# A change to a kernel

A Trainium2 kernel in Tile. Each change is traced through the code before it is run; then its result is given, and at the end why.

## The inputs

From the reference program:

~~~python
kernel_name = 'mk_hybrid_d1_jaxref_r4_6a0e86'
~~~

The reference program's inputs, by name, type and shape:

~~~text
L0_attn_a_x: float32 [4, 1024, 256]
L0_attn_a_w_qkv: float32 [768, 256]
L0_attn_a_w_gated: float32 [256, 256]
L0_attn_a_w_proj: float32 [256, 256]
L0_attn_a_gn_weight: float32 [256]
L0_attn_a_gn_bias: float32 [256]
L0_attn_b_time_maa_x: float32 [256]
L0_attn_b_time_maa_wkvrg: float32 [5, 256]
L0_attn_b_tm_w1: float32 [256, 160]
L0_attn_b_tm_w2: float32 [5, 32, 256]
L0_attn_b_time_decay: float32 [256]
L0_attn_b_td_w1: float32 [256, 64]
L0_attn_b_td_w2: float32 [64, 256]
L0_attn_b_time_faaaa: float32 [16, 16]
L0_attn_b_Wr: float32 [256, 256]
L0_attn_b_Wk: float32 [256, 256]
L0_attn_b_Wv: float32 [256, 256]
L0_attn_b_Wg: float32 [256, 256]
L0_attn_b_Wo: float32 [256, 256]
L0_attn_b_ln_w: float32 [256]
L0_attn_b_ln_b: float32 [256]
L0_ffn_Wg: float32 [8, 256]
L0_ffn_bg: float32 [8]
L0_ffn_w1: float32 [8, 512, 256]
L0_ffn_w2: float32 [8, 256, 256]
~~~

## The kernel

This version passes the check below. Parts that the changes do not touch are left out, as marked.

~~~python
from contextlib import ExitStack
import numpy as np
import concourse.bass as bass
import concourse.tile as tile
from concourse import mybir
from concourse.ap import dram_disjoint_views
from concourse._compat import with_exitstack
F32 = mybir.dt.float32
I32 = mybir.dt.int32
AF = mybir.ActivationFunctionType
ALU = mybir.AluOpType
AX = mybir.AxisListType
P = 128
B, T, C = 4, 1024, 256
KC = C // P
BLK = 512
NB = T // BLK
NT = BLK // P
H, D = 16, 16
GH = P // D
E = 8
DFF = 512
EPS = 1e-5
NEG = -3.0e38
GRP = 4
O_ID, O_CAUSAL, O_AVG, O_ONES, O_GAMMA = 0, 128, 256, 384, 512
O_HEAD = 768
O_PAR = O_HEAD + GH
O_KEY = O_PAR + 2
O_TRI = O_KEY + E
O_ALL = O_TRI + P
O_STEP = O_ALL + P
NTT = B * T // P
O_CHAIN = O_STEP + NTT
O_NUM = O_CHAIN + NTT * E
NSL = 2 * NTT + E - 1
N_CONST = O_NUM + NSL
V_GNW, V_GNB, V_MAAX, V_MAA, V_DECAY, V_U, V_LNW, V_LNB = 0, 1, 2, 3, 8, 9, 10, 11
N_VEC = 12
@with_exitstack
def hybrid_kernel(
    ctx: ExitStack,
    tc: tile.TileContext,
    x: bass.AP,
    rope: bass.AP,
    consts: bass.AP,
    vecs: bass.AP,
    w_qkv: bass.AP,
# ... lines 49 to 59 left out
    router: bass.AP,
    router_b: bass.AP,
    w1: bass.AP,
    w2: bass.AP,
    out: bass.AP,
):
    nc = tc.nc
    mm = nc.tensor.matmul
    keep = ctx.enter_context(tc.tile_pool(name="keep", bufs=1))
    small = ctx.enter_context(tc.tile_pool(name="small", bufs=4))
    ps = ctx.enter_context(tc.tile_pool(name="ps", bufs=4, space=bass.MemoryType.PSUM))
    ps2 = ctx.enter_context(tc.tile_pool(name="ps2", bufs=2, space=bass.MemoryType.PSUM))
    ps3 = ctx.enter_context(tc.tile_pool(name="ps3", bufs=2, space=bass.MemoryType.PSUM))
    def bank(pool, shape, name, tag):
        t = pool.tile([P, 512], F32, name=name, tag=tag)
        n = int(np.prod(shape[1:]))
        if len(shape) == 2:
            return t[:, :n]
        return t[:, :n].rearrange("p (a b) -> p a b", b=shape[2])
    def psum(shape, name):
        return bank(ps, shape, name, "mm")
    cst = keep.tile([P, N_CONST], F32, name="cst")
    nc.sync.dma_start(out=cst, in_=consts)
    res = {}
    def load_x(b):
        for k in range(NB):
            r = keep.tile([P, NT, C], F32, name=f"res{b}_{k}", tag=f"res{b}_{k}")
            nc.sync.dma_start(
                out=r, in_=x[b, k * BLK : (k + 1) * BLK, :].rearrange("(i p) c -> p i c", p=P)
            )
            res[b, k] = r
    load_x(0)
    vec = keep.tile([P, KC, N_VEC], F32, name="vec")
    nc.sync.dma_start(out=vec, in_=vecs.rearrange("p (k n) -> p k n", k=KC))
    ident = cst[:, O_ID : O_ID + P]
    causal = cst[:, O_CAUSAL : O_CAUSAL + P]
    avg = cst[:, O_AVG : O_AVG + P]
    ones = cst[:, O_ONES : O_ONES + P]
    gamma = cst[:, O_GAMMA : O_GAMMA + 2 * P].rearrange("p (g c) -> p g c", g=KC)
    heads = cst[:, O_HEAD : O_HEAD + GH]
# ... lines 100 to 102 left out
    before = cst[:, O_TRI : O_TRI + P]
# ... lines 104 to 107 left out
    mhalf = keep.tile([P, 64], F32, name="mhalf")
    nc.gpsimd.memset(mhalf, -0.5)
    def weight(src, name, pool=keep):
        n = src.shape[1]
        t = pool.tile([P, KC, n], F32, name=name)
        nc.sync.dma_start(out=t, in_=src.rearrange("(k p) n -> p k n", p=P))
        return t
    def inv_sqrt(o, var, n, name, scale=1.0):
        t = small.tile([P, n], F32, name=name, tag=f"var{n}", bufs=2)
        nc.gpsimd.tensor_scalar(t, var, scale, EPS, ALU.mult, ALU.add)
        nc.gpsimd.tensor_tensor(o, t, mhalf[:, :n], ALU.pow)
    def norm_t(r, xT, off, work, who, bufs=2):
        xns = []
        mv = small.tile([P, NT, 2], F32, name=f"{who}mv", tag="mv")
        for i in range(NT):
            st = small.tile([P, 6], F32, name=f"{who}st", tag="st")
            nc.vector.bn_stats(st, r[:, i, :])
            nc.vector.bn_aggr(mv[:, i, :], st)
        rstd = small.tile([P, NT], F32, name=f"{who}rstd", tag="rstd")
        inv_sqrt(rstd, mv[:, :, 1], NT, f"{who}ve")
        tp = [psum([P, BLK], f"{who}tp{k}") for k in range(KC)]
        for i in range(NT):
            xn = work.tile([P, C], F32, name=f"{who}xn", tag=f"{who}xn", bufs=bufs)
            xns.append(xn)
            nc.vector.tensor_scalar(
                xn, r[:, i, :], mv[:, i, 0:1], rstd[:, i : i + 1], ALU.subtract, ALU.mult
            )
            for k in range(KC):
                nc.tensor.transpose(
                    tp[k][:, i * P : (i + 1) * P], xn[:, k * P : (k + 1) * P], ident
                )
        for k in range(KC):
            nc.scalar.copy(xT[:, k, off : off + BLK], tp[k])
        return xns
    def retention(b, pa, wqkv, wgate, wproj, tab):
        xT, gT = [], []
        for k in range(NB):
            t = pa.tile([P, KC, BLK], F32, name="a_xT", tag="a_xT", bufs=3)
            norm_t(res[b, k], t, 0, pa, "a_")
            xT.append(t)
            g = pa.tile([P, KC, BLK], F32, name="a_gT", tag="a_gT", bufs=2)
# ... lines 149 to 155 left out
        yT = pa.tile([P, KC, T], F32, name="a_yT", tag="a_yT", bufs=1)
        stats = small.tile([P, KC, NB, 6], F32, name="a_stats", tag="a_stats", bufs=2)
        state = None
        for ch in range(T // P):
# ... lines 160 to 169 left out
            v = pa.tile([P, C], F32, name="a_v", tag="a_v", bufs=2)
            nc.scalar.copy(v, vp)
            t1 = pa.tile([P, 2 * C], F32, name="a_t1", tag="a_t1", bufs=2)
            t2 = pa.tile([P, 2 * C], F32, name="a_t2", tag="a_t2", bufs=2)
            qk = pa.tile([P, 2 * C], F32, name="a_qk", tag="a_qk", bufs=2)
# ... lines 175 to 181 left out
            qT = pa.tile([P, KC, P], F32, name="a_qT", tag="a_qT", bufs=2)
            kE = pa.tile([P, KC, P], F32, name="a_kE", tag="a_kE", bufs=2)
            kO = pa.tile([P, KC, P], F32, name="a_kO", tag="a_kO", bufs=2)
# ... lines 185 to 188 left out
            for j in range(4):
# ... lines 190 to 195 left out
                pt = pa.tile([P, 4, P], F32, name="a_pt", tag="a_pt", bufs=5)
# ... lines 197 to 212 left out
            if ch < T // P - 1:
# ... lines 214 to 217 left out
                new = pa.tile([P, KC, P], F32, name="a_state", tag="a_state", bufs=2)
                if state is None:
                    nc.vector.tensor_mul(new, kv, gamma)
                else:
                    ssum = pa.tile([P, KC, P], F32, name="a_ssum", tag="a_ssum", bufs=2)
# ... lines 223 to 225 left out
            y = pa.tile([P, C], F32, name="a_y", tag="a_y", bufs=2)
# ... lines 227 to 231 left out
        mv = small.tile([P, KC, 2], F32, name="a_gmv", tag="a_gmv", bufs=2)
# ... lines 233 to 236 left out
        mp = psum([P, KC], "a_mp")
        mm(mp, lhsT=avg, rhs=mv[:, :, 0], start=True, stop=True)
        mean = small.tile([P, KC], F32, name="a_mean", tag="a_mean", bufs=2)
        nc.vector.tensor_copy(mean, mp)
        dev = small.tile([P, KC], F32, name="a_dev", tag="a_dev", bufs=2)
        nc.vector.tensor_sub(dev, mv[:, :, 0], mean)
        nc.vector.tensor_mul(dev, dev, dev)
        spread = small.tile([P, KC], F32, name="a_spread", tag="a_spread", bufs=2)
        nc.vector.tensor_add(spread, dev, mv[:, :, 1])
        vp = psum([P, KC], "a_varp")
        mm(vp, lhsT=avg, rhs=spread, start=True, stop=True)
        var = small.tile([P, KC], F32, name="a_var", tag="a_var", bufs=2)
        nc.vector.tensor_copy(var, vp)
        rstd = small.tile([P, KC], F32, name="a_rs", tag="a_rs", bufs=2)
        inv_sqrt(rstd, var, KC, "a_gve")
        scale = small.tile([P, KC], F32, name="a_scale", tag="a_scale", bufs=2)
        nc.vector.tensor_mul(scale, rstd, vec[:, :, V_GNW])
        for k in range(NB):
            oT = pa.tile([P, KC, BLK], F32, name="a_oT", tag="a_xT", bufs=3)
            for g in range(KC):
                yn = pa.tile([P, BLK], F32, name="a_yn", tag="a_t1", bufs=2)
# ... lines 258 to 265 left out
            project(oT, wproj, res[b, k], "a_")
    def project(zT, w, r, who):
        for i in range(0, NT, 2):
            op = psum([P, 2, C], f"{who}op")
            for n in range(2):
                for c in range(KC):
                    mm(op[:, n, :], lhsT=zT[:, c, (i + n) * P : (i + n + 1) * P], rhs=w[:, c, :],
                       start=(c == 0), stop=(c == KC - 1))
            nc.vector.tensor_add(r[:, i : i + 2, :], op, r[:, i : i + 2, :])
    def moe(pm, last):
        def sm(shape, name, dt=F32):
            return pm.tile(shape, dt, name=name, tag=name, bufs=1)
        xns = []
        logit = sm([P, NTT, E], "m_logit")
        for bk in range(B * NB):
            r = res[bk // NB, bk % NB]
            tT = pm.tile([P, KC, BLK], F32, name="m_tT", tag="m_tT", bufs=2)
            xns += norm_t(r, tT, 0, pm, "m_", 4 * NB * B)
            lp = psum([P, NT, E], "m_lp")
            for i in range(NT):
                for c in range(KC):
                    mm(lp[:, i, :], lhsT=tT[:, c, i * P : (i + 1) * P], rhs=wr[:, c, :],
                       start=(c == 0), stop=(c == KC - 1))
            nc.vector.tensor_add(
                logit[:, bk * NT : (bk + 1) * NT, :], lp,
                bias.unsqueeze(1).to_broadcast([P, NT, E]),
            )
        def wide(t):
            return t.unsqueeze(2).to_broadcast([P, NTT, E])
        tops, hots = [], []
# ... lines 296 to 311 left out
        both = sm([P, NTT, E], "m_both")
        nc.vector.tensor_add(both, hots[0], hots[1])
        rp = psum([P, NTT * E], "m_rank")
        mm(rp, lhsT=before, rhs=both.rearrange("p i e -> p (i e)"), start=True, stop=True)
        np_ = psum([P, NTT * E], "m_count")
        mm(np_, lhsT=every, rhs=both.rearrange("p i e -> p (i e)"), start=True, stop=True)
# ... lines 318 to 324 left out
        more = sm([P, E, NTT], "m_more")
# ... lines 326 to 328 left out
        tiles = sm([P, E], "m_tiles")
# ... lines 330 to 338 left out
        of = sm([P, NSL], "m_of")
# ... lines 340 to 351 left out
        at = []
# ... lines 353 to 375 left out
        p2 = sm([P, NTT], "m_p2")
# ... lines 377 to 379 left out
        def fetch(j):
            if j % GRP == 0:
                n = min(GRP, NSL - j)
                t = pm.tile([P, GRP, C], F32, name="m_xg", tag="m_xg", bufs=2)
# ... lines 384 to 393 left out
            xt[j] = pm.tile([P, KC, P], F32, name="m_xt", tag="m_xt", bufs=2)
            nc.scalar.copy(xt[j], tp)
        def up(j):
            hp = psum([P, DFF], "m_hp")
            for c in range(KC):
                mm(hp, lhsT=xt[j][:, c, :],
                   rhs=w1a[:, bass.ds(ev[j], 1), c, :].rearrange("p o n -> p (o n)"),
                   start=(c == 0), stop=(c == KC - 1))
            sg = pm.tile([P, C], F32, name="m_sg", tag="m_sg", bufs=2)
            nc.scalar.activation(sg, hp[:, 0:C], AF.Silu)
            act[j] = pm.tile([P, C], F32, name="m_a", tag="m_a", bufs=2)
            nc.vector.tensor_mul(act[j], hp[:, C : 2 * C], sg)
        def turn(j):
            tp = bank(ps3, [P, KC, P], "m_atp", "p3")
            for c in range(KC):
                nc.tensor.transpose(tp[:, c, :], act[j][:, c * P : (c + 1) * P], ident)
            aT[j] = pm.tile([P, KC, P], F32, name="m_aT", tag="m_aT", bufs=2)
            nc.vector.tensor_copy(aT[j], tp)
        def down(j):
# ... lines 413 to 417 left out
            if j % GRP == 0:
                yg[j // GRP] = pm.tile([P, GRP, C], F32, name="m_yg", tag="m_yg", bufs=2)
            t = yg[j // GRP]
            nc.scalar.copy(t[:, j % GRP, :], op)
            if j % GRP == GRP - 1 or j == NSL - 1:
# ... lines 423 to 426 left out
                )
        def expert(j):
            ev[j] = nc.tensor.value_load(ofi[0:1, j : j + 1], min_val=0, max_val=E - 1)
        with tc.manual_schedule(engines={mybir.EngineType.PE}):
# ... lines 431 to 443 left out
        for i in range(NTT):
            b, k = divmod(i // NT, NB)
            for n in range(2):
                y = pm.tile([P, C], F32, name="m_y", tag="m_y", bufs=6)
# ... lines 448 to 452 left out
                nc.vector.scalar_tensor_tensor(
                    r, y, share[n][:, i : i + 1], r, ALU.mult, ALU.add
                )
            if last and i % NT == NT - 1:
                store(b, k)
    def store(b, k):
        nc.sync.dma_start(
            out=out[b, k * BLK : (k + 1) * BLK, :].rearrange("(i p) c -> p i c", p=P),
            in_=res[b, k],
        )
    def rwkv(b, pw, w):
        carry = pw.tile([P, KC, D], F32, name="w_carry", tag="w_carry", bufs=2)
        prev = None
        for k in range(NB):
            r = res[b, k]
            xT = pw.tile([P, KC, BLK + 1], F32, name="w_xT", tag="w_xT", bufs=2)
            if k == 0:
                nc.gpsimd.memset(xT[:, :, 0:1], 0.0)
            else:
                nc.gpsimd.tensor_copy(xT[:, :, 0:1], prev[:, :, BLK : BLK + 1])
            prev = xT
            norm_t(r, xT, 1, pw, "w_")
            now = xT[:, :, 1 : BLK + 1]
            sx = pw.tile([P, KC, BLK], F32, name="w_sx", tag="w_sx", bufs=1)
            nc.vector.tensor_sub(sx, xT[:, :, 0:BLK], now)
            def half(name):
                return pw.tile([P, BLK], F32, name=name, tag="w_t", bufs=3)
            def full(name, bufs=1, n=BLK):
                return pw.tile([P, KC, n], F32, name=name, tag=name, bufs=bufs)
            def mixed():
                return pw.tile([P, KC, BLK], F32, name="w_xf", tag="w_xf", bufs=2)
            xx = mixed()
            for c in range(KC):
                nc.vector.scalar_tensor_tensor(
                    xx[:, c, :], sx[:, c, :], vec[:, c, V_MAAX : V_MAAX + 1], now[:, c, :],
                    ALU.mult, ALU.add,
                )
            m0 = pw.tile([P, BLK], F32, name="w_m0", tag="w_m0", bufs=1)
            m1 = pw.tile([32, BLK], F32, name="w_m1", tag="w_m1", bufs=1)
            for dst, lo, n in ((m0, 0, P), (m1, P, 32)):
                mp = psum([P, BLK], "w_mp")
                for c in range(KC):
                    mm(mp[:n, :], lhsT=w["tm_w1"][:, c, lo : lo + n], rhs=xx[:, c, :],
                       start=(c == 0), stop=(c == KC - 1))
                nc.scalar.activation(dst, mp[:n, :], AF.Tanh)
            def mix(f):
                xf = mixed()
                rows = slice(32 * f, 32 * f + 32) if f < 4 else slice(0, 32)
                a, m = (w["tm_w2a"], m0) if f < 4 else (w["tm_w2b"], m1)
                for c in range(KC):
                    dp = psum([P, BLK], "w_dp")
                    mm(dp, lhsT=a[rows, c * P : (c + 1) * P], rhs=m[rows, :], start=True, stop=True)
                    t = half("w_dm")
                    nc.vector.scalar_tensor_tensor(
                        t, dp, vec[:, c, V_MAA + f : V_MAA + f + 1], sx[:, c, :], ALU.add, ALU.mult
                    )
                    nc.gpsimd.tensor_add(xf[:, c, :], t, now[:, c, :])
                return xf
            def projected(xf, wt, n, emit):
                for m in range(n):
                    pp = psum([P, BLK], "w_pp")
                    for c in range(KC):
                        mm(pp, lhsT=wt[:, c, m * P : (m + 1) * P], rhs=xf[:, c, :],
                           start=(c == 0), stop=(c == KC - 1))
                    emit(m, pp)
            xf = mix(0)
            tp = psum([P, BLK], "w_twp")
            for c in range(KC):
                mm(tp[:64, :], lhsT=w["td_w1"][:, c, :], rhs=xf[:, c, :],
                   start=(c == 0), stop=(c == KC - 1))
            tw = half("w_tw")
            nc.scalar.activation(tw[:64, :], tp[:64, :], AF.Tanh)
            wT = full("w_wT", n=BLK + 1)
            nc.gpsimd.memset(wT[:, :, 0:1], 1.0)
            for m in range(KC):
                wp = psum([P, BLK], "w_wp")
                mm(wp, lhsT=w["td_w2"][:, m * P : (m + 1) * P], rhs=tw[:64, :],
                   start=True, stop=True)
                ew = half("w_ew")
                nc.scalar.activation(ew, wp, AF.Exp, bias=vec[:, m, V_DECAY : V_DECAY + 1])
                nc.scalar.activation(wT[:, m, 1 : BLK + 1], ew, AF.Exp, scale=-1.0)
            kT, vT, rT, gT = full("w_kT"), full("w_vT"), full("w_rT"), full("w_gT")
            projected(mix(1), w["k"], KC, lambda m, p: nc.scalar.copy(kT[:, m, :], p))
            projected(mix(2), w["v"], KC, lambda m, p: nc.scalar.copy(vT[:, m, :], p))
            projected(mix(3), w["r"], KC, lambda m, p: nc.scalar.copy(rT[:, m, :], p))
            projected(mix(4), w["g"], KC,
                      lambda m, p: nc.scalar.activation(gT[:, m, :], p, AF.Silu))
            y = pw.tile([P, NT, C], F32, name="w_y", tag="w_y", bufs=1)
            for g in range(KC):
                ruk = half("w_ruk")
                nc.vector.scalar_tensor_tensor(
                    ruk, kT[:, g, :], vec[:, g, V_U : V_U + 1], rT[:, g, :], ALU.mult, ALU.mult
                )
                cp = psum([P, BLK], "w_cp")
                mm(cp, lhsT=ones, rhs=ruk, start=True, stop=True)
                bonus = half("w_bonus")
                nc.vector.tensor_mul(bonus, cp, vT[:, g, :])
                yp = bank(ps3, [P, NT, P], "w_yp", "p3")
                for i in range(NT):
                    mm(yp[:, i, :], lhsT=bonus[:, i * P : (i + 1) * P], rhs=ident,
                       start=(i == 0), stop=False)
                for n in range(D):
                    vb = bank(ps2, [P, BLK], "w_vb", "p2")
                    mm(vb, lhsT=w["pick"][:, n, :], rhs=vT[:, g, :], start=True, stop=True)
                    a = w["a"][n % len(w["a"])]
                    nc.vector.tensor_mul(a[:, 1 : BLK + 1], vb, kT[:, g, :])
                    s = pw.tile([P, BLK + 1], F32, name="w_s", tag="w_s", bufs=2)
                    nc.vector.tensor_tensor_scan(
                        s, wT[:, g, :], a, 0.0 if k == 0 else carry[:, g, n : n + 1],
                        ALU.mult, ALU.add,
                    )
                    if k < NB - 1:
                        nc.gpsimd.tensor_copy(carry[:, g, n : n + 1], s[:, BLK : BLK + 1])
                    rs = pw.tile([P, BLK], F32, name="w_rs", tag="w_rs", bufs=2)
                    nc.vector.tensor_mul(rs, s[:, 0:BLK], rT[:, g, :])
                    for i in range(NT):
                        mm(yp[:, i, n::D], lhsT=rs[:, i * P : (i + 1) * P], rhs=heads,
                           start=False, stop=(n == D - 1 and i == NT - 1))
                nc.scalar.copy(y[:, :, g * P : (g + 1) * P], yp)
            NH = NT * H
            y3 = y.rearrange("p i (h v) -> p (i h) v", v=D)
            tot = small.tile([P, NH], F32, name="w_tot", tag="w_tot", bufs=2)
            nc.vector.tensor_reduce(tot, y3, AX.X, ALU.add)
            yc = pw.tile([P, NT, C], F32, name="w_yc", tag="w_yc", bufs=1)
            c3 = yc.rearrange("p i (h v) -> p (i h) v", v=D)
            nc.vector.scalar_tensor_tensor(
                c3, tot.unsqueeze(2).to_broadcast([P, NH, D]), -1.0 / D, y3, ALU.mult, ALU.add
            )
            nc.scalar.activation(y, yc, AF.Square)
            sq = small.tile([P, NH], F32, name="w_sq", tag="w_sq", bufs=2)
            nc.vector.tensor_reduce(sq, y3, AX.X, ALU.add)
            rstd = small.tile([P, NH], F32, name="w_rstd", tag="w_rstd", bufs=2)
            inv_sqrt(rstd, sq, NH, "w_ve2", 1.0 / D)
            nc.vector.tensor_mul(c3, c3, rstd.unsqueeze(2).to_broadcast([P, NH, D]))
            zT = mixed()
            for g in range(KC):
                tp = psum([P, BLK], "w_tpy")
                for i in range(NT):
                    nc.tensor.transpose(
                        tp[:, i * P : (i + 1) * P], yc[:, i, g * P : (g + 1) * P], ident
                    )
                t = half("w_yl")
                nc.scalar.activation(
                    t, tp, AF.Identity, scale=vec[:, g, V_LNW : V_LNW + 1],
                    bias=vec[:, g, V_LNB : V_LNB + 1],
                )
                nc.vector.tensor_mul(zT[:, g, :], t, gT[:, g, :])
            project(zT, w["o"], r, "w_")
    xg_all = tc.dram_tile([NSL * P, C], F32, name="xg_all")
    yg_all = tc.dram_tile([NSL * P, C], F32, name="yg_all")
    xg_views = dram_disjoint_views(xg_all, 2 * NTT)
    wr = weight(router, "wr")
    bias = keep.tile([P, E], F32, name="bias")
    nc.sync.dma_start(out=bias, in_=router_b.partition_broadcast(P))
    w1a = keep.tile([P, E, KC, DFF], F32, name="w1a")
    w2a = keep.tile([P, E, KC, C], F32, name="w2a")
    with tc.tile_pool(name="pa", bufs=1) as pa:
        wqkv = weight(w_qkv, "wqkv", pa)
        wgate = weight(w_gated, "wgate", pa)
        tab = pa.tile([P, T // P, 2, 2 * C], F32, name="tab")
        for h in range(4):
# ... lines 614 to 616 left out
            )
        wproj = weight(w_proj, "wproj", pa)
        for b in range(1, B):
            load_x(b)
        for e in range(E):
            nc.sync.dma_start(out=w1a[:, e, :, :], in_=w1[e].rearrange("(k p) n -> p k n", p=P))
            nc.sync.dma_start(out=w2a[:, e, :, :], in_=w2[e].rearrange("(k p) n -> p k n", p=P))
        zero = pa.tile([P, GRP, C], F32, name="zero")
        nc.gpsimd.memset(zero, 0.0)
        for j0 in range(0, NSL, GRP):
            n = min(GRP, NSL - j0)
            nc.sync.dma_start(
                out=xg_all[j0 * P : (j0 + n) * P, :].rearrange("(j p) c -> p j c", p=P),
                in_=zero[:, 0:n, :],
            )
        for b in range(B):
            retention(b, pa, wqkv, wgate, wproj, tab)
    with tc.tile_pool(name="pm1", bufs=1) as pm:
        moe(pm, False)
    with tc.tile_pool(name="pw", bufs=1) as pw:
        w = {n: weight(s, f"w_{n}", pw) for n, s in
             (("tm_w1", tm_w1), ("td_w1", td_w1), ("k", w_k), ("v", w_v), ("r", w_r), ("g", w_g),
              ("o", w_o))}
        w["tm_w2a"] = pw.tile([P, C], F32, name="tm_w2a")
        nc.sync.dma_start(out=w["tm_w2a"], in_=tm_w2[0:P, :])
        w["tm_w2b"] = pw.tile([32, C], F32, name="tm_w2b")
        nc.sync.dma_start(out=w["tm_w2b"], in_=tm_w2[P : P + 32, :])
        w["td_w2"] = pw.tile([64, C], F32, name="td_w2")
        nc.sync.dma_start(out=w["td_w2"], in_=td_w2)
        w["pick"] = pw.tile([P, D, P], F32, name="pick")
        for n in range(D):
            nc.gpsimd.tensor_copy(
                w["pick"][:, n, :].rearrange("p (h k) -> p h k", k=D),
                ident.rearrange("p (h v) -> p h v", v=D)[:, :, n : n + 1]
                .to_broadcast([P, GH, D]),
            )
        w["a"] = []
        for n in range(2):
            a = pw.tile([P, BLK + 1], F32, name=f"w_a{n}")
            nc.gpsimd.memset(a[:, 0:1], 0.0)
            w["a"].append(a)
        for b in range(B):
            rwkv(b, pw, w)
    with tc.tile_pool(name="pm2", bufs=1) as pm:
        moe(pm, True)
def rope_tables():
    f = np.float32
    half = np.arange(0, D, 2, dtype=f)
    inv = (f(1.0) / f(10000.0) ** (half / f(D))).astype(f)
    t = np.arange(T, dtype=f)
    freq = np.repeat(t[:, None] * inv[None, :], 2, axis=-1).astype(f)
    sv = ((half + f(0.4 * D)) / f(1.4 * D)).astype(f)
    scale = np.repeat(sv[None, :] ** ((t - T // 2) / f(512.0))[:, None], 2, axis=-1)
    freq, scale = freq.astype(np.float64), scale.astype(np.float64)
    gamma = (f(1.0) - f(2.0) ** (f(-5.0) - np.arange(H, dtype=f))).astype(np.float64)
    pos = np.arange(T) % P
    up = gamma[None, :] ** pos[:, None]
    sign = np.where(np.arange(D) % 2 == 0, -1.0, 1.0)
    out = np.empty((T, 2, 2, H, D), np.float64)
    for j, (s, g) in enumerate(((scale * D**-0.5, up), (1.0 / scale, 1.0 / up))):
        out[:, 0, j] = (np.cos(freq) * s)[:, None, :] * g[:, :, None]
        out[:, 1, j] = (np.sin(freq) * s * sign)[:, None, :] * g[:, :, None]
    out = out.reshape(T // P, P, 2 * 2 * C).transpose(1, 0, 2)
    return np.ascontiguousarray(out.reshape(P, -1).astype(f))
def constants():
    c = np.zeros((P, N_CONST), np.float32)
    i = np.arange(P)
    block = i[:, None] // D == i[None, :] // D
# ... lines 685 to 693 left out
    c[:, O_PAR + 1] = (i // D) % 2 == 1
    c[:, O_KEY : O_KEY + E] = np.arange(E, 0, -1)
    c[:, O_TRI : O_TRI + P] = i[:, None] < i[None, :]
    c[:, O_ALL : O_ALL + P] = 1.0
    c[:, O_STEP : O_STEP + NTT] = P * np.arange(NTT)
    c[:, O_CHAIN : O_CHAIN + NTT * E] = np.arange(NTT * E) % NTT > 0
    c[:, O_NUM : O_NUM + NSL] = np.arange(NSL)
    return c
def kernel(**inputs):
    import concourse.bacc as bacc
    from concourse.bass_utils import run_bass_kernel_spmd
    g = {k: np.asarray(v) for k, v in inputs.items()}
    a, b, f = "L0_attn_a_", "L0_attn_b_", "L0_ffn_"
    rows = [g[a + "gn_weight"], g[a + "gn_bias"], g[b + "time_maa_x"], *g[b + "time_maa_wkvrg"],
            g[b + "time_decay"], g[b + "time_faaaa"].reshape(C), g[b + "ln_w"], g[b + "ln_b"]]
    vecs = np.stack(rows).reshape(N_VEC, KC, P).transpose(2, 1, 0).reshape(P, KC * N_VEC)
    given = {
        "x": g[a + "x"],
        "rope": rope_tables(),
        "consts": constants(),
        "vecs": vecs,
        "w_qkv": g[a + "w_qkv"].T,
        "w_gated": g[a + "w_gated"].T,
        "w_proj": g[a + "w_proj"].T,
        "tm_w1": g[b + "tm_w1"],
        "tm_w2": g[b + "tm_w2"].reshape(5 * 32, C),
        "td_w1": g[b + "td_w1"],
        "td_w2": g[b + "td_w2"],
        "w_r": g[b + "Wr"],
        "w_k": g[b + "Wk"],
        "w_v": g[b + "Wv"],
        "w_g": g[b + "Wg"],
        "w_o": g[b + "Wo"],
        "router": g[f + "Wg"].T,
        "router_b": g[f + "bg"],
        "w1": g[f + "w1"].transpose(0, 2, 1),
        "w2": g[f + "w2"].transpose(0, 2, 1),
    }
    nc = bacc.Bacc("TRN2", target_bir_lowering=False, num_devices=1)
    arrays, args = {}, {}
    for name, v in given.items():
        v = np.ascontiguousarray(v)
        arrays[f"in_{name}"] = v
        args[name] = nc.dram_tensor(
            f"in_{name}", v.shape, mybir.dt.from_np(v.dtype), kind="ExternalInput"
        ).ap()
    args["out"] = nc.dram_tensor("out_0", (B, T, C), F32, kind="ExternalOutput").ap()
    with tile.TileContext(nc) as tc:
        hybrid_kernel(tc, **args)
    r = run_bass_kernel_spmd(nc, [arrays], core_ids=[0])
    return r.results[0]["out_0"]
~~~

## The check

Each version is built for the chip and then run in the instruction-level simulator with its race detector on. The run must end, and the outputs must be finite and agree with the reference within bounds. A version can fail by a data race, a semaphore race, a deadlock, NaN or inf, wrong values, a read of memory that it has not written, or a refusal by the build. The simulator fills memory that was never written with NaN and refuses most reads of bytes that still belong to an earlier tile. Tile gives a tile its slot at its first write; tiles of one tag take their slots in the order in which the code first writes them, while other ready work may be reordered; a deadlock over slots is found when the kernel is built.

## Change 1, to the kernel above

~~~diff
--- before.py
+++ after.py
@@ -34,7 +34,15 @@
 O_CHAIN = O_STEP + NTT
 O_NUM = O_CHAIN + NTT * E
 NSL = 2 * NTT + E - 1
-N_CONST = O_NUM + NSL
+N_KEEP = O_NUM + NSL
+O_PICK = 0
+O_SEL = O_PICK + 4 * P
+O_SUM = O_SEL + 4 * 32
+O_CEN = O_SUM + P
+O_VAR = O_CEN + P
+O_REP = O_VAR + KC * 32
+N_MORE = O_REP + KC * P
+N_CONST = N_KEEP + N_MORE
 V_GNW, V_GNB, V_MAAX, V_MAA, V_DECAY, V_U, V_LNW, V_LNB = 0, 1, 2, 3, 8, 9, 10, 11
 N_VEC = 12
 @with_exitstack
@@ -67,9 +75,8 @@
     mm = nc.tensor.matmul
     keep = ctx.enter_context(tc.tile_pool(name="keep", bufs=1))
     small = ctx.enter_context(tc.tile_pool(name="small", bufs=4))
-    ps = ctx.enter_context(tc.tile_pool(name="ps", bufs=4, space=bass.MemoryType.PSUM))
-    ps2 = ctx.enter_context(tc.tile_pool(name="ps2", bufs=2, space=bass.MemoryType.PSUM))
-    ps3 = ctx.enter_context(tc.tile_pool(name="ps3", bufs=2, space=bass.MemoryType.PSUM))
+    def banks(name, bufs):
+        return tc.tile_pool(name=name, bufs=bufs, space=bass.MemoryType.PSUM)
     def bank(pool, shape, name, tag):
         t = pool.tile([P, 512], F32, name=name, tag=tag)
         n = int(np.prod(shape[1:]))
@@ -78,8 +85,8 @@
         return t[:, :n].rearrange("p (a b) -> p a b", b=shape[2])
     def psum(shape, name):
         return bank(ps, shape, name, "mm")
-    cst = keep.tile([P, N_CONST], F32, name="cst")
-    nc.sync.dma_start(out=cst, in_=consts)
+    cst = keep.tile([P, N_KEEP], F32, name="cst")
+    nc.sync.dma_start(out=cst, in_=consts[:, 0:N_KEEP])
     res = {}
     def load_x(b):
         for k in range(NB):
@@ -275,6 +282,11 @@
     def moe(pm, last):
         def sm(shape, name, dt=F32):
             return pm.tile(shape, dt, name=name, tag=name, bufs=1)
+        w1a = pm.tile([P, E, KC, DFF], F32, name="w1a")
+        w2a = pm.tile([P, E, KC, C], F32, name="w2a")
+        for e in range(E):
+            nc.sync.dma_start(out=w1a[:, e, :, :], in_=w1[e].rearrange("(k p) n -> p k n", p=P))
+            nc.sync.dma_start(out=w2a[:, e, :, :], in_=w2[e].rearrange("(k p) n -> p k n", p=P))
         xns = []
         logit = sm([P, NTT, E], "m_logit")
         for bk in range(B * NB):
@@ -460,153 +472,184 @@
             out=out[b, k * BLK : (k + 1) * BLK, :].rearrange("(i p) c -> p i c", p=P),
             in_=res[b, k],
         )
-    def rwkv(b, pw, w):
-        carry = pw.tile([P, KC, D], F32, name="w_carry", tag="w_carry", bufs=2)
-        prev = None
-        for k in range(NB):
-            r = res[b, k]
-            xT = pw.tile([P, KC, BLK + 1], F32, name="w_xT", tag="w_xT", bufs=2)
-            if k == 0:
-                nc.gpsimd.memset(xT[:, :, 0:1], 0.0)
-            else:
-                nc.gpsimd.tensor_copy(xT[:, :, 0:1], prev[:, :, BLK : BLK + 1])
-            prev = xT
-            norm_t(r, xT, 1, pw, "w_")
-            now = xT[:, :, 1 : BLK + 1]
-            sx = pw.tile([P, KC, BLK], F32, name="w_sx", tag="w_sx", bufs=1)
-            nc.vector.tensor_sub(sx, xT[:, :, 0:BLK], now)
-            def half(name):
-                return pw.tile([P, BLK], F32, name=name, tag="w_t", bufs=3)
-            def full(name, bufs=1, n=BLK):
-                return pw.tile([P, KC, n], F32, name=name, tag=name, bufs=bufs)
-            def mixed():
-                return pw.tile([P, KC, BLK], F32, name="w_xf", tag="w_xf", bufs=2)
-            xx = mixed()
+    def rwkv(b, k, pw, w, vbank, ybank, link):
+        r = res[b, k]
+        xT = pw.tile([P, KC, BLK + 1], F32, name="w_xT", tag="w_xT", bufs=2)
+        if k == 0:
+            nc.gpsimd.memset(xT[:, :, 0:1], 0.0)
+        else:
+            nc.gpsimd.tensor_copy(xT[:, :, 0:1], link["x"][:, :, BLK : BLK + 1])
+        link["x"] = xT
+        norm_t(r, xT, 1, pw, "w_")
+        now = xT[:, :, 1 : BLK + 1]
+        sx = pw.tile([P, KC, BLK], F32, name="w_sx", tag="w_sx", bufs=1)
+        nc.gpsimd.tensor_sub(sx, xT[:, :, 0:BLK], now)
+        def half(name):
+            return pw.tile([P, BLK], F32, name=name, tag="w_t", bufs=4)
+        def full(name, bufs=2, n=BLK):
+            return pw.tile([P, KC, n], F32, name=name, tag=name, bufs=bufs)
+        def mixed():
+            return pw.tile([P, KC, BLK], F32, name="w_xf", tag="w_xf", bufs=2)
+        xx = mixed()
+        for c in range(KC):
+            nc.vector.scalar_tensor_tensor(
+                xx[:, c, :], sx[:, c, :], vec[:, c, V_MAAX : V_MAAX + 1], now[:, c, :],
+                ALU.mult, ALU.add,
+            )
+        m0 = pw.tile([P, BLK], F32, name="w_m0", tag="w_m0", bufs=1)
+        m1 = pw.tile([32, BLK], F32, name="w_m1", tag="w_m1", bufs=1)
+        for dst, lo, n in ((m0, 0, P), (m1, P, 32)):
+            mp = psum([P, BLK], "w_mp")
             for c in range(KC):
+                mm(mp[:n, :], lhsT=w["tm_w1"][:, c, lo : lo + n], rhs=xx[:, c, :],
+                   start=(c == 0), stop=(c == KC - 1))
+            nc.scalar.activation(dst, mp[:n, :], AF.Tanh)
+        def mix(f):
+            xf = mixed()
+            rows = slice(32 * f, 32 * f + 32) if f < 4 else slice(0, 32)
+            a, m = (w["tm_w2a"], m0) if f < 4 else (w["tm_w2b"], m1)
+            for c in range(KC):
+                dp = psum([P, BLK], "w_dp")
+                mm(dp, lhsT=a[rows, c * P : (c + 1) * P], rhs=m[rows, :], start=True, stop=True)
+                t = half("w_dm")
                 nc.vector.scalar_tensor_tensor(
-                    xx[:, c, :], sx[:, c, :], vec[:, c, V_MAAX : V_MAAX + 1], now[:, c, :],
-                    ALU.mult, ALU.add,
-                )
-            m0 = pw.tile([P, BLK], F32, name="w_m0", tag="w_m0", bufs=1)
-            m1 = pw.tile([32, BLK], F32, name="w_m1", tag="w_m1", bufs=1)
-            for dst, lo, n in ((m0, 0, P), (m1, P, 32)):
-                mp = psum([P, BLK], "w_mp")
+                    t, dp, vec[:, c, V_MAA + f : V_MAA + f + 1], sx[:, c, :], ALU.add, ALU.mult
+                )
+                nc.gpsimd.tensor_add(xf[:, c, :], t, now[:, c, :])
+            return xf
+        def projected(xf, wt, n, emit):
+            for m in range(n):
+                pp = psum([P, BLK], "w_pp")
                 for c in range(KC):
-                    mm(mp[:n, :], lhsT=w["tm_w1"][:, c, lo : lo + n], rhs=xx[:, c, :],
+                    mm(pp, lhsT=wt[:, c, m * P : (m + 1) * P], rhs=xf[:, c, :],
                        start=(c == 0), stop=(c == KC - 1))
-                nc.scalar.activation(dst, mp[:n, :], AF.Tanh)
-            def mix(f):
-                xf = mixed()
-                rows = slice(32 * f, 32 * f + 32) if f < 4 else slice(0, 32)
-                a, m = (w["tm_w2a"], m0) if f < 4 else (w["tm_w2b"], m1)
-                for c in range(KC):
-                    dp = psum([P, BLK], "w_dp")
-                    mm(dp, lhsT=a[rows, c * P : (c + 1) * P], rhs=m[rows, :], start=True, stop=True)
-                    t = half("w_dm")
-                    nc.vector.scalar_tensor_tensor(
-                        t, dp, vec[:, c, V_MAA + f : V_MAA + f + 1], sx[:, c, :], ALU.add, ALU.mult
+                emit(m, pp)
+        xf = mix(0)
+        tp = psum([P, BLK], "w_twp")
+        for c in range(KC):
+            mm(tp[:64, :], lhsT=w["td_w1"][:, c, :], rhs=xf[:, c, :],
+               start=(c == 0), stop=(c == KC - 1))
+        tw = half("w_tw")
+        nc.scalar.activation(tw[:64, :], tp[:64, :], AF.Tanh)
+        wT = full("w_wT", n=BLK + 1)
+        nc.gpsimd.memset(wT[:, :, 0:1], 1.0)
+        for m in range(KC):
+            wp = psum([P, BLK], "w_wp")
+            mm(wp, lhsT=w["td_w2"][:, m * P : (m + 1) * P], rhs=tw[:64, :],
+               start=True, stop=True)
+            ew = half("w_ew")
+            nc.scalar.activation(ew, wp, AF.Exp, bias=vec[:, m, V_DECAY : V_DECAY + 1])
+            nc.scalar.activation(wT[:, m, 1 : BLK + 1], ew, AF.Exp, scale=-1.0)
+        kT, vT, rT, gT = full("w_kT"), full("w_vT"), full("w_rT"), full("w_gT")
+        projected(mix(2), w["v"], KC, lambda m, p: nc.scalar.copy(vT[:, m, :], p))
+        projected(mix(1), w["k"], KC, lambda m, p: nc.scalar.copy(kT[:, m, :], p))
+        projected(mix(3), w["r"], KC, lambda m, p: nc.scalar.copy(rT[:, m, :], p))
+        projected(mix(4), w["g"], KC,
+                  lambda m, p: nc.scalar.activation(gT[:, m, :], p, AF.Silu))
+        yield
+        old = link["carry"] if k > 0 else None
+        carry = link["carry"] = pw.tile([P, KC, 4, 4], F32, name="w_carry", tag="w_carry", bufs=2)
+        ys = []
+        for g in range(KC):
+            ruk = half("w_ruk")
+            nc.vector.scalar_tensor_tensor(
+                ruk, kT[:, g, :], vec[:, g, V_U : V_U + 1], rT[:, g, :], ALU.mult, ALU.mult
+            )
+            cp = psum([P, BLK], "w_cp")
+            mm(cp, lhsT=w["sum"], rhs=ruk, start=True, stop=True)
+            bonus = half("w_bonus")
+            nc.vector.tensor_mul(bonus, cp, vT[:, g, :])
+            yp = bank(ybank, [P, BLK], "w_yp", "yp")
+            for q in range(4):
+                mm(yp[32 * q : 32 * q + 32, :], lhsT=ident[:, 32 * q : 32 * q + 32], rhs=bonus,
+                   start=True, stop=False, skip_group_check=True)
+            for i in range(4):
+                vb = vbank.tile([P, 4, BLK], F32, name="w_vb", tag="w_vb")
+                for q in range(4):
+                    rows = slice(32 * q, 32 * q + 32)
+                    mm(vb[:, q, :], lhsT=w["pick"][rows, i, :], rhs=vT[rows, g, :],
+                       start=True, stop=True)
+                a = w["a"][i % 2]
+                nc.vector.tensor_mul(
+                    a[:, :, 1 : BLK + 1], vb,
+                    kT[:, g, :].unsqueeze(1).to_broadcast([P, 4, BLK]),
+                )
+                s = pw.tile([P, 4, BLK + 1], F32, name="w_s", tag="w_s", bufs=3)
+                for q in range(4):
+                    nc.vector.tensor_tensor_scan(
+                        s[:, q, :], wT[:, g, :], a[:, q, :],
+                        0.0 if old is None else old[:, g, i, q : q + 1], ALU.mult, ALU.add,
                     )
-                    nc.gpsimd.tensor_add(xf[:, c, :], t, now[:, c, :])
-                return xf
-            def projected(xf, wt, n, emit):
-                for m in range(n):
-                    pp = psum([P, BLK], "w_pp")
-                    for c in range(KC):
-                        mm(pp, lhsT=wt[:, c, m * P : (m + 1) * P], rhs=xf[:, c, :],
-                           start=(c == 0), stop=(c == KC - 1))
-                    emit(m, pp)
-            xf = mix(0)
-            tp = psum([P, BLK], "w_twp")
-            for c in range(KC):
-                mm(tp[:64, :], lhsT=w["td_w1"][:, c, :], rhs=xf[:, c, :],
-                   start=(c == 0), stop=(c == KC - 1))
-            tw = half("w_tw")
-            nc.scalar.activation(tw[:64, :], tp[:64, :], AF.Tanh)
-            wT = full("w_wT", n=BLK + 1)
-            nc.gpsimd.memset(wT[:, :, 0:1], 1.0)
-            for m in range(KC):
-                wp = psum([P, BLK], "w_wp")
-                mm(wp, lhsT=w["td_w2"][:, m * P : (m + 1) * P], rhs=tw[:64, :],
+                if k < NB - 1:
+                    nc.scalar.copy(
+                        carry[:, g, i, :].unsqueeze(2), s[:, :, BLK : BLK + 1]
+                    )
+                nc.gpsimd.tensor_mul(
+                    s[:, :, 0:BLK], s[:, :, 0:BLK],
+                    rT[:, g, :].unsqueeze(1).to_broadcast([P, 4, BLK]),
+                )
+                for q in range(4):
+                    mm(yp[32 * q : 32 * q + 32, :], lhsT=w["sel"][:, i, :], rhs=s[:, q, 0:BLK],
+                       start=False, stop=(i == 3), skip_group_check=True)
+            y = half("w_y")
+            nc.scalar.copy(y, yp)
+            ys.append(y)
+            if g == 0:
+                yield
+        sq = mixed()
+        cen = mixed()
+        for g in range(KC):
+            yc = psum([P, BLK], "w_yc")
+            mm(yc, lhsT=w["centre"], rhs=ys[g], start=True, stop=True)
+            nc.scalar.copy(cen[:, g, :], yc)
+            nc.scalar.activation(sq[:, g, :], yc, AF.Square)
+        vp = psum([P, P], "w_varp")
+        for i in range(NT):
+            for g in range(KC):
+                mm(vp[32 * i : 32 * i + 32, :], lhsT=w["var"][:, g, :],
+                   rhs=sq[:, g, i * P : (i + 1) * P], start=(g == 0), stop=(g == KC - 1),
+                   skip_group_check=True)
+        rstd = rsqrt(vp, pw)
+        zT = mixed()
+        for g in range(KC):
+            rp = psum([P, BLK], "w_rp")
+            for i in range(NT):
+                rows = slice(32 * i, 32 * i + 32)
+                mm(rp[:, i * P : (i + 1) * P], lhsT=w["rep"][rows, g, :], rhs=rstd[rows, :],
                    start=True, stop=True)
-                ew = half("w_ew")
-                nc.scalar.activation(ew, wp, AF.Exp, bias=vec[:, m, V_DECAY : V_DECAY + 1])
-                nc.scalar.activation(wT[:, m, 1 : BLK + 1], ew, AF.Exp, scale=-1.0)
-            kT, vT, rT, gT = full("w_kT"), full("w_vT"), full("w_rT"), full("w_gT")
-            projected(mix(1), w["k"], KC, lambda m, p: nc.scalar.copy(kT[:, m, :], p))
-            projected(mix(2), w["v"], KC, lambda m, p: nc.scalar.copy(vT[:, m, :], p))
-            projected(mix(3), w["r"], KC, lambda m, p: nc.scalar.copy(rT[:, m, :], p))
-            projected(mix(4), w["g"], KC,
-                      lambda m, p: nc.scalar.activation(gT[:, m, :], p, AF.Silu))
-            y = pw.tile([P, NT, C], F32, name="w_y", tag="w_y", bufs=1)
-            for g in range(KC):
-                ruk = half("w_ruk")
-                nc.vector.scalar_tensor_tensor(
-                    ruk, kT[:, g, :], vec[:, g, V_U : V_U + 1], rT[:, g, :], ALU.mult, ALU.mult
-                )
-                cp = psum([P, BLK], "w_cp")
-                mm(cp, lhsT=ones, rhs=ruk, start=True, stop=True)
-                bonus = half("w_bonus")
-                nc.vector.tensor_mul(bonus, cp, vT[:, g, :])
-                yp = bank(ps3, [P, NT, P], "w_yp", "p3")
-                for i in range(NT):
-                    mm(yp[:, i, :], lhsT=bonus[:, i * P : (i + 1) * P], rhs=ident,
-                       start=(i == 0), stop=False)
-                for n in range(D):
-                    vb = bank(ps2, [P, BLK], "w_vb", "p2")
-                    mm(vb, lhsT=w["pick"][:, n, :], rhs=vT[:, g, :], start=True, stop=True)
-                    a = w["a"][n % len(w["a"])]
-                    nc.vector.tensor_mul(a[:, 1 : BLK + 1], vb, kT[:, g, :])
-                    s = pw.tile([P, BLK + 1], F32, name="w_s", tag="w_s", bufs=2)
-                    nc.vector.tensor_tensor_scan(
-                        s, wT[:, g, :], a, 0.0 if k == 0 else carry[:, g, n : n + 1],
-                        ALU.mult, ALU.add,
-                    )
-                    if k < NB - 1:
-                        nc.gpsimd.tensor_copy(carry[:, g, n : n + 1], s[:, BLK : BLK + 1])
-                    rs = pw.tile([P, BLK], F32, name="w_rs", tag="w_rs", bufs=2)
-                    nc.vector.tensor_mul(rs, s[:, 0:BLK], rT[:, g, :])
-                    for i in range(NT):
-                        mm(yp[:, i, n::D], lhsT=rs[:, i * P : (i + 1) * P], rhs=heads,
-                           start=False, stop=(n == D - 1 and i == NT - 1))
-                nc.scalar.copy(y[:, :, g * P : (g + 1) * P], yp)
-            NH = NT * H
-            y3 = y.rearrange("p i (h v) -> p (i h) v", v=D)
-            tot = small.tile([P, NH], F32, name="w_tot", tag="w_tot", bufs=2)
-            nc.vector.tensor_reduce(tot, y3, AX.X, ALU.add)
-            yc = pw.tile([P, NT, C], F32, name="w_yc", tag="w_yc", bufs=1)
-            c3 = yc.rearrange("p i (h v) -> p (i h) v", v=D)
-            nc.vector.scalar_tensor_tensor(
-                c3, tot.unsqueeze(2).to_broadcast([P, NH, D]), -1.0 / D, y3, ALU.mult, ALU.add
+            t = half("w_yn")
+            nc.vector.tensor_mul(t, cen[:, g, :], rp)
+            t2 = half("w_yl")
+            nc.scalar.activation(
+                t2, t, AF.Identity, scale=w["lnw"][:, g, :], bias=w["lnb"][:, g, :]
             )
-            nc.scalar.activation(y, yc, AF.Square)
-            sq = small.tile([P, NH], F32, name="w_sq", tag="w_sq", bufs=2)
-            nc.vector.tensor_reduce(sq, y3, AX.X, ALU.add)
-            rstd = small.tile([P, NH], F32, name="w_rstd", tag="w_rstd", bufs=2)
-            inv_sqrt(rstd, sq, NH, "w_ve2", 1.0 / D)
-            nc.vector.tensor_mul(c3, c3, rstd.unsqueeze(2).to_broadcast([P, NH, D]))
-            zT = mixed()
-            for g in range(KC):
-                tp = psum([P, BLK], "w_tpy")
-                for i in range(NT):
-                    nc.tensor.transpose(
-                        tp[:, i * P : (i + 1) * P], yc[:, i, g * P : (g + 1) * P], ident
-                    )
-                t = half("w_yl")
-                nc.scalar.activation(
-                    t, tp, AF.Identity, scale=vec[:, g, V_LNW : V_LNW + 1],
-                    bias=vec[:, g, V_LNB : V_LNB + 1],
-                )
-                nc.vector.tensor_mul(zT[:, g, :], t, gT[:, g, :])
-            project(zT, w["o"], r, "w_")
+            nc.gpsimd.tensor_mul(zT[:, g, :], t2, gT[:, g, :])
+        project(zT, w["o"], r, "w_")
+    def rsqrt(var, pool):
+        def t(name, dt=F32):
+            return pool.tile([P, P], dt, name=name, tag=name, bufs=2)
+        x = t("q_x")
+        nc.vector.tensor_scalar_add(x, var, EPS)
+        h = t("q_h", I32)
+        nc.vector.tensor_single_scalar(h, x.bitcast(I32), 1, op=ALU.logical_shift_right)
+        y = t("q_y")
+        nc.vector.tensor_scalar(y.bitcast(I32), h, -1, 0x5F3759DF, ALU.mult, ALU.add)
+        for _ in range(4):
+            e = t("q_e")
+            nc.vector.scalar_tensor_tensor(e, y, -0.5, y, ALU.mult, ALU.mult)
+            nc.vector.tensor_mul(e, e, x)
+            n = t("q_y")
+            nc.vector.scalar_tensor_tensor(n, e, 1.5, y, ALU.add, ALU.mult)
+            y = n
+        return y
     xg_all = tc.dram_tile([NSL * P, C], F32, name="xg_all")
     yg_all = tc.dram_tile([NSL * P, C], F32, name="yg_all")
     xg_views = dram_disjoint_views(xg_all, 2 * NTT)
     wr = weight(router, "wr")
     bias = keep.tile([P, E], F32, name="bias")
     nc.sync.dma_start(out=bias, in_=router_b.partition_broadcast(P))
-    w1a = keep.tile([P, E, KC, DFF], F32, name="w1a")
-    w2a = keep.tile([P, E, KC, C], F32, name="w2a")
-    with tc.tile_pool(name="pa", bufs=1) as pa:
+    with tc.tile_pool(name="pa", bufs=1) as pa, banks("ps", 4) as ps, banks("ps2", 2) as ps2, \
+            banks("ps3", 2) as ps3:
         wqkv = weight(w_qkv, "wqkv", pa)
         wgate = weight(w_gated, "wgate", pa)
         tab = pa.tile([P, T // P, 2, 2 * C], F32, name="tab")
@@ -618,9 +661,6 @@
         wproj = weight(w_proj, "wproj", pa)
         for b in range(1, B):
             load_x(b)
-        for e in range(E):
-            nc.sync.dma_start(out=w1a[:, e, :, :], in_=w1[e].rearrange("(k p) n -> p k n", p=P))
-            nc.sync.dma_start(out=w2a[:, e, :, :], in_=w2[e].rearrange("(k p) n -> p k n", p=P))
         zero = pa.tile([P, GRP, C], F32, name="zero")
         nc.gpsimd.memset(zero, 0.0)
         for j0 in range(0, NSL, GRP):
@@ -631,33 +671,69 @@
             )
         for b in range(B):
             retention(b, pa, wqkv, wgate, wproj, tab)
-    with tc.tile_pool(name="pm1", bufs=1) as pm:
+    with tc.tile_pool(name="pm1", bufs=1) as pm, banks("ps", 4) as ps, banks("ps2", 2) as ps2, \
+            banks("ps3", 2) as ps3:
         moe(pm, False)
-    with tc.tile_pool(name="pw", bufs=1) as pw:
+    with tc.tile_pool(name="pw", bufs=1) as pw, banks("ps", 3) as ps, banks("vb", 1) as vbank, \
+            banks("yp", 1) as ybank:
+        more = pw.tile([P, N_MORE], F32, name="more")
+        nc.sync.dma_start(out=more, in_=consts[:, N_KEEP:N_CONST])
+        def cols(o, n, k=None):
+            t = more[:, o : o + n * (k or 1)]
+            return t if k is None else t.rearrange("p (k n) -> p k n", k=k)
         w = {n: weight(s, f"w_{n}", pw) for n, s in
-             (("tm_w1", tm_w1), ("td_w1", td_w1), ("k", w_k), ("v", w_v), ("r", w_r), ("g", w_g),
-              ("o", w_o))}
+             (("tm_w1", tm_w1), ("td_w1", td_w1), ("k", w_k), ("r", w_r))}
+        w["pick"], w["sel"] = cols(O_PICK, P, 4), cols(O_SEL, 32, 4)
+        w["sum"], w["centre"] = cols(O_SUM, P), cols(O_CEN, P)
+        w["var"], w["rep"] = cols(O_VAR, 32, KC), cols(O_REP, P, KC)
         w["tm_w2a"] = pw.tile([P, C], F32, name="tm_w2a")
         nc.sync.dma_start(out=w["tm_w2a"], in_=tm_w2[0:P, :])
         w["tm_w2b"] = pw.tile([32, C], F32, name="tm_w2b")
         nc.sync.dma_start(out=w["tm_w2b"], in_=tm_w2[P : P + 32, :])
         w["td_w2"] = pw.tile([64, C], F32, name="td_w2")
         nc.sync.dma_start(out=w["td_w2"], in_=td_w2)
-        w["pick"] = pw.tile([P, D, P], F32, name="pick")
-        for n in range(D):
-            nc.gpsimd.tensor_copy(
-                w["pick"][:, n, :].rearrange("p (h k) -> p h k", k=D),
-                ident.rearrange("p (h v) -> p h v", v=D)[:, :, n : n + 1]
-                .to_broadcast([P, GH, D]),
-            )
+        for n, src in (("v", w_v), ("g", w_g)):
+            t = pw.tile([P, KC, C], F32, name=f"w_{n}")
+            flat = pw.tile([P, KC, C], F32, name=f"w_{n}0", tag="w_xf", bufs=2)
+            nc.sync.dma_start(out=flat, in_=src.rearrange("(k p) n -> p k n", p=P))
+            for c in range(KC):
+                for g in range(KC):
+                    nc.gpsimd.tensor_copy(
+                        t[:, c, g * P : (g + 1) * P].rearrange("p (q i h) -> p q i h", q=4, i=4),
+                        flat[:, c, g * P : (g + 1) * P].rearrange(
+                            "p (h i q) -> p q i h", i=4, q=4),
+                    )
+            w[n] = t
+        w["o"] = pw.tile([P, KC, C], F32, name="w_o")
+        ln = pw.tile([P, KC, N_VEC], F32, name="w_ln")
+        for q in range(4):
+            for i in range(4):
+                rows = slice(32 * q + GH * i, 32 * q + GH * (i + 1))
+                nc.sync.dma_start(
+                    out=w["o"][rows, :, :],
+                    in_=w_o.rearrange("(g h n) c -> n h g c", g=KC, n=D)[4 * i + q],
+                )
+                nc.sync.dma_start(
+                    out=ln[rows, :, :],
+                    in_=vecs.rearrange("(h n) (k m) -> n h k m", n=D, k=KC)[4 * i + q],
+                )
+        w["lnw"], w["lnb"] = ln[:, :, V_LNW : V_LNW + 1], ln[:, :, V_LNB : V_LNB + 1]
         w["a"] = []
         for n in range(2):
-            a = pw.tile([P, BLK + 1], F32, name=f"w_a{n}")
-            nc.gpsimd.memset(a[:, 0:1], 0.0)
+            a = pw.tile([P, 4, BLK + 1], F32, name=f"w_a{n}")
+            nc.gpsimd.memset(a[:, :, 0:1], 0.0)
             w["a"].append(a)
-        for b in range(B):
-            rwkv(b, pw, w)
-    with tc.tile_pool(name="pm2", bufs=1) as pm:
+        link = {}
+        todo = [rwkv(b, k, pw, w, vbank, ybank, link) for b in range(B) for k in range(NB)]
+        next(todo[0])
+        for j, block in enumerate(todo):
+            next(block)
+            if j + 1 < len(todo):
+                next(todo[j + 1])
+            for _ in block:
+                pass
+    with tc.tile_pool(name="pm2", bufs=1) as pm, banks("ps", 4) as ps, banks("ps2", 2) as ps2, \
+            banks("ps3", 2) as ps3:
         moe(pm, True)
 def rope_tables():
     f = np.float32
@@ -698,6 +774,21 @@
     c[:, O_STEP : O_STEP + NTT] = P * np.arange(NTT)
     c[:, O_CHAIN : O_CHAIN + NTT * E] = np.arange(NTT * E) % NTT > 0
     c[:, O_NUM : O_NUM + NSL] = np.arange(NSL)
+    m = c[:, N_KEEP:]
+    head, part = i % GH, i // GH % 4
+    for j in range(4):
+        m[:, O_PICK + j * P : O_PICK + (j + 1) * P] = (
+            (part == j)[:, None] & (head[:, None] == i[None, :] // D))
+        r = np.arange(32)
+        m[:, O_SEL + j * 32 : O_SEL + (j + 1) * 32] = (
+            (i[:, None] // D == r[None, :] % GH) & (r[None, :] // GH == j))
+    m[:, O_SUM : O_SUM + P] = i[:, None] // D == head[None, :]
+    same = head[:, None] == head[None, :]
+    m[:, O_CEN : O_CEN + P] = np.eye(P) - same / D
+    for g in range(KC):
+        m[:, O_VAR + g * 32 : O_VAR + (g + 1) * 32] = (
+            (head + GH * g)[:, None] == np.arange(32)[None, :]) / D
+        m[:, O_REP + g * P : O_REP + (g + 1) * P] = (i % 32)[:, None] == (head + GH * g)[None, :]
     return c
 def kernel(**inputs):
     import concourse.bacc as bacc
~~~

### Trace

1. Hunks, in order.
 - Constants: `N_KEEP` replaces the old `N_CONST`, and `N_MORE` columns are added.
 - PSUM pools: the kernel-wide `ps`, `ps2`, `ps3` become pools opened per phase through `banks`.
 - `cst` loads only `consts[:, 0:N_KEEP]`.
 - `moe` allocates and loads `w1a`, `w2a` in `pm`.
 - `rwkv` becomes a generator per block (b, k): permuted v/g channels, four-bank `w_vb`, quadrant outputs `yp`, `w_carry` as `[P, KC, 4, 4]`, tags `w_t` (4), `w_xf` (2), `w_s` (3), and double-buffered `w_kT` to `w_gT`.
 - `rsqrt` is new, with tags `q_x`, `q_h`, `q_y`, `q_e`.
 - Phase set-up: `more`, permuted `w_v`, `w_g`, `w_o`, `w_ln`, four-wide `w_a`, and the driver loop over `todo`.
 - `constants()` fills the new columns.

2. Constants. O_PAR=776, O_KEY=778, O_TRI=786, O_ALL=914, O_STEP=1042, O_CHAIN=1074, O_NUM=1330, NSL=71, so N_KEEP=1401. For the second part: O_SEL=512, O_SUM=640, O_CEN=768, O_VAR=896, O_REP=960, N_MORE=1216. `m = c[:, N_KEEP:]` is a view 1216 wide, and `cols(O_PICK, P, 4)`-style slices stay inside it: the last one, `cols(O_REP, P, KC)`, ends at 960+256=1216. Some lines of `constants` are left out; the new columns are all printed.

3. PSUM. Retention and moe phases use 4+2+2=8 banks. The rwkv phase has `ps` 3, `vb` 1 x (4x512x4 = 8192 B = 4 banks), and `yp` 1: 8 banks. `psum` reads `ps` when called, after each `with` binds it. The name is the same local in all phases.

4. SBUF in the rwkv phase. `w_a` is 16416 B, `w_s` 24624, k/v/r/g 32768, `wT` 8208, `xT` 8208, `w_t` 8192, `w_xf` 8192, and the rest about 34 KiB. That is near 138 KiB, plus about 38 KiB of visible `keep`. The trn2 limit is about 208 KiB, so there is ample room. In moe the 48 KiB of expert weights only moves from `keep` to `pm`; `down` is partly left out, but its enclosing `moe` now has `w2a` as a local.

5. Permutation. Set-up maps `"p (h i q) -> p q i h"`, so row 32q+8i+h of `vT` holds channel 16h+4i+q. `w_o` row 32q+8i+h takes `n = 4 * i + q`, and `w_ln` does likewise. In `constants`, `head = i % 8` gives h and `part = i // 8 % 4` gives i. `pick` for i on rows of quadrant q therefore broadcasts value 4i+q to each head's 16 key rows. `sel` sums each head's 16 rows into row 8i+h of quadrant q. `sum`, `centre` and `var` agree with that. No value error appears here.

6. Generator order, slots. For j=0: part 1 of block 0, then g=0, then part 1 of block 1, then g=1 and the tail. Does `ys[0]`, held in `w_t` across part 1 of the next block, starve it? Part 1 holds at most `tw` plus an `ew` or a `w_dm` or two, and slots come from a free pool, leaving 3. At g=1, `ruk` and `bonus` die before `y` is needed by the tail. In the tail `ys` are read by the `yc` matmuls before `t` and `t2` need slots. `w_xf`: `cen` and `sq` take two slots; `zT` takes the slot of `sq` after the `vp` matmuls. `kT`..`gT` of blocks j and j+1 coexist in two slots; block j+2 comes after the tail of j. No cycle appears.

7. Carries. `link["x"]` is set in part 1 in block order. `link["carry"]` is read at the start of part 2 of block j, after part 2 of j-1 has replaced it. For k=0 `old` is None. For k=1 the scan's initial value is `old[:, g, i, q : q + 1]`, written by `nc.scalar.copy` from the last column before the in-place GpSimd multiply, which covers columns 0:512 only. The k=1 carry tile is never written and never read.

8. `rsqrt`. The shift on int32 is exact. `h * -1 + 0x5F3759DF` goes through fp32, losing some tens of units in the last places of the bit pattern. This only perturbs a seed that four Newton steps refine: e=-0.5y²x, n=(e+1.5)y. Rows of `vp` for unused heads are 0, giving a finite rsqrt(1e-5). `q_y` alternates two slots. Closed.

9. `vb` matmuls. `rows = slice(32 * q, 32 * q + 32)`: K=32, so each q is a distinct row tile. The outputs are `vb[:, q, :]`, 2048 B apart, one bank each. Row tiles may run at once, but in four different banks. For the next i, bank q again takes row tile q, after VectorE's read frees the single slot. Closed by `vb[:, q, :]`.

10. `yp` and `vp`. Outputs start at partitions 32q with K=128 in every matmul: column tiles of one bank, disjoint quadrants. The Trainium skill's PSUM page says different column tiles may access one bank at the same time. `start=True` clears bits only in the quadrant written, so the four groups are independent. Closed.

11. `rp`. The lines are `rp = psum([P, BLK], "w_rp")` and `mm(rp[:, i * P : (i + 1) * P], lhsT=w["rep"][rows, g, :], rhs=rstd[rows, :], start=True, stop=True)` with `rows = slice(32 * i, 32 * i + 32)`. For i=0: row tile 0, columns 0..127, partitions 0..127. For i=1: row tile 32, columns 128..255 of the same 2 KiB bank. For i=3: row tile 96, columns 384..511. All four write one bank in all four quadrants, from four row tiles. Does anything separate them? Both are TensorE instructions on one queue, with nothing between them on another engine, and disjoint columns give no data dependency. The Trainium skill's TensorE page states that matmuls in distinct row groups run concurrently, starting about 4 ns apart. The PSUM page states that different row tiles may not access one bank at the same time, that software must order them, and that doing so raises a collision at 4 or more fp32 columns; here there are 128. Tile gives two TensorE instructions queue order only, and its own advice is a separate PSUM tile per row tile. In step 9 each row tile has its own bank; here it has not.

12. Is the old code a counter-example? `mix` also uses K=32 rows, but each `dp` is written by one matmul, in its own tile, and reuse of a slot waits for the reader. The four-matmuls-in-one-bank form with differing rows is new. It occurs in the tail of the first block, for g=0, and again in every block.

13. Ranking. Steps 2 to 10 leave no earlier fault. Step 11 is a PSUM bank conflict between unordered TensorE writes, present on every schedule since nothing orders the four matmuls. The values themselves would be right, so the forecast is a race report rather than wrong numbers. What stays open is whether the simulator's detector covers row tiles.

Verdict before the run: it fails with a data race (chance of passing: 23 in 100).

### Result

The version failed with a data race.

~~~text
PsumBankConflict: PSUM bank conflict (core 0): PE WRITE(w_rp_7305) and the earlier PE WRITE(w_rp_7305) both use PSUM bank 0, partitions 0-31, and nothing orders them: the earlier instruction is PE instruction #2506 and engine PE is only synchronized with PE instructions through #2502. PSUM collision: two Tensor Engine matmuls from different row tiles (stationary operands at SBUF partitions 0 and 32, tiling mode 32x128) write the same PSUM bank quadrant (partitions 0-127 and 0-127) without ordering. The PE array runs different row tiles of one tiling mode concurrently; on trn2 this is NRT error 1004 (PSUM_COLLISION) at 4 or more fp32 columns per matmul and silently wrong sums at 1-2 columns.
Prior Instruction I-7306 :  PE Matmult wait:S[DVE_49]>=1010 out=[dt.float32@w_rp_7305_set:[[512, 128], [1, 128]]] in=[dt.float32@q_y_7302_set:[[128, 32], [1, 128]], dt.float32@more_6704_set+960:[[1216, 32], [1, 128]]] start_tensor_calc=True stop_tensor_calc=True tile_size=(32, 128) tile_position=(0, 0) 
Current Instruction I-7307 :  PE Matmult out=[dt.float32@w_rp_7305_set+128:[[512, 128], [1, 128]]] in=[dt.float32@q_y_7302_set+4096:[[128, 32], [1, 128]], dt.float32@more_6704_set+39872:[[1216, 32], [1, 128]]] start_tensor_calc=True stop_tensor_calc=True tile_size=(32, 128) tile_position=(32, 0) 
~~~

## Trying a fix

Step 11 found this: the message's w_rp writes are i=0 and i=1, whose `rep` and `rstd` rows start at partitions 0 and 32, at tile positions (0, 0) and (32, 0). Element offset +128 stays inside bank 0, where queue order does not separate them.

~~~diff
--- before.py
+++ after.py
@@ -613,11 +613,14 @@
         zT = mixed()
         for g in range(KC):
-            rp = psum([P, BLK], "w_rp")
+            rp = vbank.tile([P, 4, BLK], F32, name="w_rp", tag="w_vb")
             for i in range(NT):
                 rows = slice(32 * i, 32 * i + 32)
-                mm(rp[:, i * P : (i + 1) * P], lhsT=w["rep"][rows, g, :], rhs=rstd[rows, :],
+                mm(rp[:, i, 0:P], lhsT=w["rep"][rows, g, :], rhs=rstd[rows, :],
                    start=True, stop=True)
             t = half("w_yn")
-            nc.vector.tensor_mul(t, cen[:, g, :], rp)
+            nc.vector.tensor_mul(
+                t.rearrange("p (i n) -> p i n", n=P),
+                cen[:, g, :].rearrange("p (i n) -> p i n", n=P), rp[:, :, 0:P],
+            )
             t2 = half("w_yl")
             nc.scalar.activation(
~~~

Each row tile now writes its own bank of the four-bank `w_vb` slot, as `vb` already does. PSUM stays at 8 banks. VectorE reads only the 128 written columns of each bank. The single slot now also serves the tail, in code order after the block's last `vb` and before the next block's first, so no cycle is expected. Later blocks and the second `moe` have not been simulated, so a hidden fault there remains the main risk. Chance of passing: 86 in 100.

The patched version passed the check.

The pass confirms that one bank per row tile cures the fault, and the later blocks and the second `moe` ended clean too; the patched version was not run on a chip. It gives up an overlap: with the single `w_vb` slot, the `w_rp` matmuls of g=1 wait for VectorE's read of g=0, and the next block's first `vb` waits for the last such read. No other printed place needs mending.

## Why change 1 failed

The deciding rule stands in the message and on the PSUM page cited in step 11: different row tiles may not write one bank × quadrant at once, and software must order them.

Before the change no such matmuls existed: `rstd` was multiplied in by VectorE, and the several matmuls into one `yp` bank contracted over all 128 rows.

The fault is one that a trn2 chip would meet: error 1004 was measured from 4 fp32 columns per matmul up, and these matmuls write 128 each. This kernel on a chip: not run.

The trace in hindsight. Step 11 decided it and holds: row tiles, shared bank and missing order. The message bears it out for row tiles 0 and 32, the pair that it reports. The result settles the doubt left in step 13: the detector does cover row tiles of one engine. Steps 9 and 10 fit the outcome, since the patched version keeps the `vb`, `yp` and `vp` matmuls unchanged and uses for `rp` the layout of step 9. Steps 2 and 4 touched left-out lines of `constants` and `down`; the verdict did not rest on them. No second fault showed.

To carry over. When a change slices the contraction rows of matmuls into row tiles (K=32 here), check whether matmuls of different row tiles of one tiling mode write the same PSUM bank and quadrant: disjoint columns and queue order do not separate them, so give each row tile its own bank, contract over all 128 rows in one matmul, or put a real wait or an explicit drain between the writes.
